# A change to a kernel

A Trainium2 kernel in raw Bass. Each change is traced through the code before it is run; then its result is given, and at the end why.

## The inputs

From the reference program:

~~~python
kernel_name = 'mk_prb_d4_jaxref_r8_629be7'
~~~

The reference program's inputs, by name, type and shape:

~~~text
L0_attn_x: float32 [4, 256, 512]
L0_attn_wq: float32 [512, 512]
L0_attn_wk: float32 [512, 512]
L0_attn_wv: float32 [512, 512]
L0_attn_wo: float32 [512, 512]
L0_ffn_gate_qweight: int32 [64, 1376]
L0_ffn_gate_scales: float32 [4, 1376]
L0_ffn_gate_qzeros: int32 [4, 172]
L0_ffn_gate_g_idx: int32 [512]
L0_ffn_up_qweight: int32 [64, 1376]
L0_ffn_up_scales: float32 [4, 1376]
L0_ffn_up_qzeros: int32 [4, 172]
L0_ffn_up_g_idx: int32 [512]
L0_ffn_down_qweight: int32 [172, 512]
L0_ffn_down_scales: float32 [10, 512]
L0_ffn_down_qzeros: int32 [10, 64]
L0_ffn_down_g_idx: int32 [1376]
L1_attn_w_qkv: float32 [768, 512]
L1_attn_b_qkv: float32 [768]
L1_attn_w_o: float32 [512, 512]
L1_attn_b_o: float32 [512]
L1_ffn_W_gate: float32 [1376, 512]
L1_ffn_W_up: float32 [1376, 512]
L1_ffn_W_down: float32 [512, 1376]
L2_attn_Wq: float32 [512, 4096]
L2_attn_bq: float32 [4096]
L2_attn_Wk: float32 [512, 4096]
L2_attn_bk: float32 [4096]
L2_attn_Wv: float32 [512, 4096]
L2_attn_bv: float32 [4096]
L2_attn_Wo: float32 [4096, 512]
L2_attn_bo: float32 [512]
L2_attn_gq: float32 [4096]
L2_attn_gk: float32 [4096]
L2_ffn_w1: float32 [1376, 512]
L2_ffn_w3: float32 [1376, 512]
L2_ffn_w2: float32 [512, 1376]
L2_ffn_lora_A1: float32 [16, 512]
L2_ffn_lora_B1: float32 [1376, 16]
L2_ffn_lora_A3: float32 [16, 512]
L2_ffn_lora_B3: float32 [1376, 16]
L2_ffn_lora_A2: float32 [16, 1376]
L2_ffn_lora_B2: float32 [512, 16]
L3_attn_wq_w: float32 [512, 512]
L3_attn_wq_b: float32 [512]
L3_attn_wk_w: float32 [16, 512]
L3_attn_wk_b: float32 [16]
L3_attn_wv_w: float32 [16, 512]
L3_attn_wv_b: float32 [16]
L3_attn_wo_w: float32 [512, 512]
L3_attn_wo_b: float32 [512]
L3_ffn_w1: float32 [1792, 512]
L3_ffn_w1_scale: float32 [14, 4]
L3_ffn_w3: float32 [1792, 512]
L3_ffn_w3_scale: float32 [14, 4]
L3_ffn_w2: float32 [512, 1792]
L3_ffn_w2_scale: float32 [4, 14]
~~~

## The kernel

This version passes the check below. Parts that the changes do not touch are left out, as marked.

~~~python
from contextlib import ExitStack
import numpy as np
import concourse.bass as bass
from concourse import mybir
P = 128
BATCH, SEQ, D = 4, 256, 512
TOK = BATCH * SEQ
HALF = 512
NH = TOK // HALF
KT = D // P
SLOTS = 4
HEADS, HD = 32, 16
HPC = P // HD
QC = HEADS // HPC
VW = HD + 1
KV1 = 8
PACK = 8
# ... lines 18 to 24 left out
RANK = 16
# ... lines 26 to 61 left out
    half = ang[:, np.arange(P) % (HD // 2)].T
# ... lines 63 to 69 left out
class Signal:
    def __init__(self, sem):
        self.sem = sem
        self.count = 1
    def reserve(self, n):
        base = self.count
# ... lines 76 to 82 stand in the diff
        def sb(name, shape, dt=F32):
            return ctx.enter_context(nc.sbuf_tensor(name, shape, dt))
        signals = []
        def sig(name):
            signals.append(Signal(ctx.enter_context(nc.semaphore(name))))
            return signals[-1]
# ... lines 89 to 101 left out
        xT = sb("xT", [P, KT, TOK])
        xn_hi = sb("xn_hi", [P, KT, TOK], F32R)
        xn_lo = sb("xn_lo", [P, KT, TOK], F32R)
# ... lines 105 to 108 left out
        def arena(*tensors):
            with ExitStack() as own:
                made = [own.enter_context(nc.sbuf_tensor(n, s, *(dt or [F32]))) for n, s, *dt in tensors]
            assert nc.sbuf_base == arena_at
            return made
        F11, F14 = -(-F0 // P), F3 // P
        x_nat, = arena(("x_nat", [P, TOK // P, D]))
        cen, sq, inv = arena(("cen", [P, KT, TOK]), ("sq", [P, KT, TOK]), ("inv", [P, TOK]))
        ROWS_DOWN = slice(64, 64 + GROUPS_DOWN)
        h0_hi, h0_lo, sgf0, hot, hot_d, packed, zero, scale, deq = arena(
            ("h0_hi", [P, F11, TOK], F32R), ("h0_lo", [P, F11, TOK], F32R), ("sgf0", [P, 2, NH, HALF]),
            ("hot", [P, F0]), ("hot_d", [P, F0]), ("packed", [P, F0 // PACK], I32),
# ... lines 121 to 129 stand in the diff
            ("at_q", [P, QC, TOK]), ("at_k", [P, QC, TOK]), ("at_v", [P, QC, TOK]),
            ("at_val", [P, TOK // P, QC, HPC, VW]), ("at_km", [P, 2, HPC, SEQ]), ("at_qs", [P, QC, SEQ]),
            ("at_p", [P, 3, 512]), ("at_pt", [P, 2, 512]), ("at_on", [P, 2, 2, P]),
            ("at_lo", [P, QC, TOK], F32R), ("at_small", [P, 64]))
# ... lines 134 to 142 left out
            ("wo_nat", [P, KT, GRP2 * P]), ("wo_hi", [P, KT, GRP2 * P], F32R), ("wo_lo", [P, KT, GRP2 * P], F32R),
            ("small2", [P, 4, 8]))
        bank = [ctx.enter_context(nc.psum_tensor(f"bank{i}", [P, 512], F32)) for i in range(8)]
        turn_bank = [bank[0], bank[1]]
        acc = [[bank[2], bank[3]], [bank[4], bank[5]]]
        qk_dram = nc.dram_tensor("qk_scratch", (H2, 2, P, TOK), F32).ap()
        phase = ctx.enter_context(nc.semaphore("phase"))
        x_in = sig("x_in")
        cst_in = sig("cst_in")
        tables_in = sig("tables_in")
        cols_in = sig("cols_in")
        adapters_in = sig("adapters_in")
        cleared = sig("cleared")
        loaded = [sig(f"loaded{j}") for j in range(SLOTS)]
# ... lines 157 to 169 left out
        out_read = sig("out_read")
        step_a = sig("step_a")
        step_b = sig("step_b")
        step_c = sig("step_c")
        step_d = sig("step_d")
        step_e = sig("step_e")
# ... lines 176 to 183 left out
        ot_ready = sig("ot_ready")
        ot_hi = sig("ot_hi")
        ot_lo = sig("ot_lo")
        km_made = sig("km_made")
# ... lines 188 to 193 stand in the diff
        sq_done = sig("sq_done")
        raw_done = [sig("raw_q_done"), sig("raw_k_done")]
        ssq_done = sig("ssq_done")
        qk_in = [sig(f"qk_in{j}") for j in range(2)]
# ... lines 198 to 208 left out
        def loop(eng, n, body):
            if n > 2:
                with eng.Fori(0, n) as it:
                    body(it)
# ... lines 213 to 222 stand in the diff
        def join(sp, stage):
            sp.wait_ge(phase, 4 * (STAGES.index(stage) + 1))
        def bcast(ap, n):
            return ap.unsqueeze(1).broadcast_to([ap.shape[0], n, ap.shape[1]])
        def tail_bcast(ap, n):
            return ap.unsqueeze(2).broadcast_to([ap.shape[0], ap.shape[1], n])
        def at(half):
            return slice(half * HALF, (half + 1) * HALF)
# ... lines 231 to 248 left out
        def sp_slot(sp, s, i):
            if isinstance(i, int) and i < SLOTS or s.mode == "direct":
                sp.wait_ge(lo.sem, s.lo0 + before(i, SLOTS))
            elif s.mode == "dequant":
                sp.wait_ge(centred.sem, s.cen0 + before(i, SLOTS))
            else:
                sp.wait_ge(turned.sem, s.turned0 + before(i, SLOTS))
        def pool_scale(pool, s, i, j, w, factors):
            pool.wait_ge(loaded[j].sem, loaded_count(s, i, j))
            v = nat[:, j, 0:w].rearrange("p (k c) -> p k c", c=P)
            nc.gpsimd.tensor_tensor(v, v, tail_bcast(factors, P), ALU.mult).then_inc(scaled.sem, 1)
        def pe_turn(pe, s, i, j, views):
# ... lines 261 to 265 left out
            for k, v in enumerate(views):
                rows, width = v.shape[0], v.free_size()
                mm = nc.tensor.transpose(turn_bank[j % 2][0:width, k * P:k * P + rows], v, ident[0:rows, 0:rows])
            mm.then_inc(turned.sem, 1)
        def pe_spread(pe, s, i, j, g, hots, first, kts, cols):
            pe.wait_ge(dequant.sem, s.deq0 + before(i, 2))
            for k, (kt, rows) in enumerate(kts):
                for b, table in ((turn_bank[j % 2], zero), (bank[6 + j % 2], scale)):
                    n = cols.stop - cols.start if isinstance(cols, slice) else P
                    mm = nc.tensor.matmul(b[0:rows, k * P:k * P + n], hots[g, first + kt * P:first + kt * P + rows],
                                          table[g, cols], start=True, stop=True)
            mm.then_inc(turned.sem, 1)
# ... lines 278 to 301 left out
        def act_hi(act, s, i, j, parts):
            if s.mode == "direct":
                act.wait_ge(loaded[j].sem, loaded_count(s, i, j))
                act.wait_ge(used.sem, s.used0 + before(i, SLOTS))
# ... lines 306 to 313 left out
        def dve_lo(dve, s, i, j, parts):
            dve.wait_ge(hi.sem, s.hi0 + i + 1)
            src = chunk_source(s, j)
# ... lines 317 to 326 stand in the diff
                                              start=first and k == 0 and x == 0,
                                              stop=last and more is None and k == len(rows) - 1 and x == 2)
                if more is not None:
                    mm = nc.tensor.matmul(to[half][:, :], *more(half), start=False, stop=True)
                if last and half == 0:
                    mm.then_inc(half0.sem, 1)
            mm.then_inc(used.sem, 1)
# ... lines 334 to 338 left out
        def xn(k, half):
# ... lines 340 to 343 left out
        def sp_start(sp):
            def get(into, dst, src):
                sp.dma_start(dst, src, allow_slow_non_contiguous=True).then_inc(into.sem, 16)
                into.count += 16
# ... lines 348 to 357 left out
        def sp_columns(sp):
            def get(dst, src):
                sp.dma_start(dst, src, allow_slow_non_contiguous=True).then_inc(cols_in.sem, 16)
                cols_in.count += 16
            b = t["L1_attn_b_qkv"]
            for kv in range(KV1):
                rows = slice(kv * HD, (kv + 1) * HD)
# ... lines 365 to 377 left out
            for n, name in enumerate(("w1", "w3")):
                get(wscale[:, n, :, :], t[f"L3_ffn_{name}_scale"].rearrange("(o n) k -> o n k", o=1)
                    .broadcast_to([P, F14, KT]))
            get(wscale2[:, :, :], t["L3_ffn_w2_scale"].rearrange("(o n) k -> o n k", o=1)
                .broadcast_to([P, KT, F14]))
# ... lines 383 to 398 stand in the diff
                ins = nc.vector.memset(x[:, :], 0.0)
            ins.then_inc(cleared.sem, 1)
            dve.wait_ge(cst_in.sem, cst_in.count)
# ... lines 402 to 416 stand in the diff
            return s
        def pe_end(pe, s):
            for n in range(TOK // P):
                if n >= 2:
                    pe.wait_ge(out_read.sem, s.out0 + n - 1)
                for k in range(KT):
                    mm = nc.tensor.transpose(turn_bank[n % 2][:, k * P:(k + 1) * P],
                                             xT[:, k, n * P:(n + 1) * P], ident)
                mm.then_inc(step_a.sem, 1)
        def dve_end(dve, s):
            for n in range(TOK // P):
                dve.wait_ge(step_a.sem, s.a0 + n + 1)
                nc.vector.tensor_copy(x_nat[:, n, :], turn_bank[n % 2][:, :]).then_inc(out_read.sem, 1)
        def sp_end(sp, s):
            for n in range(TOK // P):
                sp.wait_ge(out_read.sem, s.out0 + n + 1)
                sp.dma_start(out_rows[:, n, :], x_nat[:, n, :]).then_inc(io.sem, 16)
            sp.wait_ge(io.sem, io.count + 16 * (TOK // P))
        def plan_end():
            s = Stage()
            s.out0, s.a0 = out_read.reserve(TOK // P), step_a.reserve(TOK // P)
            return s
# ... lines 439 to 484 stand in the diff
            s.nf, s.width, s.gate, s.up, s.h, s.sg, s.hf = nf, width, gate, up, h, sgf[:, 0], sgf[:, 1]
            s.spread, s.adapters, s.scales = spread, adapters, scales
            s.half00 = half0.reserve(2 * nf)
            s.gate0, s.up0 = gate_read.reserve(2 * nf), up_read.reserve(2 * nf)
# ... lines 489 to 492 left out
        def up_rounds(eng, s, ahead, work, opening, lead=LEAD):
# ... lines 494 to 512 left out
        def sp_up(sp, s, opening=False):
            def load(i, j, ft):
# ... lines 515 to 524 left out
                else:
                    rows = up_cols(s, ft)
                    n = rows.stop - rows.start if isinstance(rows, slice) else P
                    sp.dma_start(nat[0:n, j, :], w[rows, :]).then_inc(loaded[j].sem, 16)
            up_rounds(sp, s, load, lambda i, j, ft: None, opening, LEAD_LOAD)
        def pe_up(pe, s, opening=False):
# ... lines 531 to 536 left out
            def work(i, j, ft):
                pe.wait_ge((gate_read, up_read)[j % 2].sem, (s.gate0, s.up0)[j % 2] + 2 * ft)
                more = None
                if s.adapters:
# ... lines 541 to 547 stand in the diff
                for half in range(NH):
                    if j % 2 == 0:
                        if half == 0:
                            act.wait_ge(half0.sem, s.half00 + i + 1)
                            act.wait_ge(up_read.sem, s.up0 + 2 * ft)
                        else:
                            act.wait_ge(used.sem, s.used0 + i + 1)
                        nc.scalar.activation(s.sg[:, half, :], acc[0][half][:, :], ACT.Silu).then_inc(gate_read.sem, 1)
                    else:
                        act.wait_ge(up_read.sem, s.up0 + 2 * ft + half + 1)
                        nc.scalar.activation(s.h[0][:, bass.ds(ft, 1), at(half)].rearrange("p o c -> p (o c)"),
                                             s.hf[:, half, :], ACT.Copy).then_inc(h_hi_done.sem, 1)
# ... lines 560 to 607 left out
        def sp_proj(sp, s, opening=False):
# ... lines 609 to 613 left out
        def pe_proj(pe, s, opening=False):
# ... lines 615 to 617 left out
                elif s.mode != "direct":
                    pe_turn(pe, s, i, j, c["views"](j))
            def work(i, j, c):
# ... lines 621 to 627 stand in the diff
                eng.wait_ge(half0.sem, s.half00 + tile + 1)
            else:
                eng.wait_ge(used.sem, s.used0 + i + 1)
        def act_proj(act, s, opening=False):
            def work(i, j, c):
                if s.engine != "act" or not c["last"]:
                    return
                for half in range(NH):
# ... lines 636 to 638 left out
                    nc.scalar.activation(dst, acc[c["tile"] % 2][half][0:n, :], ACT.Identity,
                                         bias=0.0 if b is None else b, scale=factor).then_inc(out_read.sem, 1)
            proj_order(s, lambda i, j, c: act_hi(act, s, i, j, c["parts"]), work, opening)
        def dve_proj(dve, s, opening=False):
# ... lines 643 to 646 left out
            def work(i, j, c):
                if s.engine != "dve" or not c["last"]:
                    return
                for half in range(NH):
# ... lines 651 to 657 left out
                    ins.then_inc(out_read.sem, 1)
# ... lines 659 to 663 left out
        def nat_views(n, rows=P, last=P):
# ... lines 665 to 675 left out
        def down_chunks(w, width, scales=None, more=None):
            found = []
            nf = -(-width // P)
            for m in range(-(-w.shape[0] // P)):
                for kts in split_kts(nf):
                    a, b = kts[0] * P, min((kts[-1] + 1) * P, width)
                    last = b - kts[-1] * P
                    n = len(kts)
                    r = min(P, w.shape[0] - m * P)
                    c = dict(loads=[(slot(slice(0, r), slice(0, b - a)), w[m * P:m * P + r, a:b])],
                             parts=whole(n, last), rows=[P] * (n - 1) + [last], views=nat_views(n, last=last),
                             first=a == 0, last=b == width, k0=kts[0], tile=m)
# ... lines 688 to 693 left out
        def packed_down_chunks(w, width):
# ... lines 695 to 697 left out
            for m in range(KT):
                for kts in split_kts(nf):
                    n = len(kts)
                    last = min(P, width - kts[-1] * P)
# ... lines 702 to 712 left out
                    found.append(dict(loads=loads, parts=whole(n, last), rows=[P] * (n - 1) + [last],
                                      kts=[(k, P if k < kts[-1] else last) for k in kts],
                                      cols=slice(m * P, (m + 1) * P), first=kts[0] == 0,
                                      last=kts[-1] == nf - 1, k0=kts[0], tile=m))
            return found
        def dve_tables(dve, s):
            def chain(ins):
                s.count += 1
                ins.then_inc(step_b.sem, 1)
                dve.wait_ge(step_b.sem, s.count)
# ... lines 723 to 752 left out
        def pe_prep(pe, s):
            for n, (x, c, half) in enumerate(s.tiles):
                if n >= 2:
                    pe.wait_ge(step_b.sem, s.b0 + n - 1)
                r = s.rope[2]
                nc.tensor.matmul(turn_bank[n % 2][:, :], cst[:, r:r + P], x[:, c, at(half)], start=True, stop=True)\
                  .then_inc(step_a.sem, 1)
            for n in range(2 * s.n_v):
                if n >= 2:
                    pe.wait_ge(v_copied.sem, s.vc0 + n - 1)
                for j in range(4):
                    tt = 4 * (n % 2) + j
                    mm = nc.tensor.transpose(bank[2 + n % 2][:, j * P:(j + 1) * P],
                                             at_v[:, n // 2, tt * P:(tt + 1) * P], ident)
                mm.then_inc(v_ready.sem, 1)
# ... lines 768 to 807 left out
        def pe_att(pe, s):
            def body(b):
# ... lines 810 to 824 left out
                def turns(n):
# ... lines 826 to 828 left out
                    for j in range(4):
                        mm = nc.tensor.transpose(bank[3 + n % 2][:, j * P:(j + 1) * P],
                                                 at_p[:, n % 3, j * P:(j + 1) * P], ident)
                    mm.then_inc(pt_ready.sem, 1)
                def values(n):
# ... lines 834 to 839 left out
                    for x in range(nh):
                        for kb in range(qt + 1):
                            j = x * (qt + 1) + kb
                            v = at_val[:, bass.ds(2 * b + kb, 1), c if s.n_v > 1 else 0, h + x, :]
                            mm = nc.tensor.matmul(o[:, qt, h + x, :], at_pt[:, n % 2, j * P:(j + 1) * P],
                                                  v.rearrange("p o d -> p (o d)"), start=kb == 0, stop=kb == qt)
                    mm.then_inc(pv_done.sem, 1)
                def turn_out(c):
                    pe.wait_ge(o_normed.sem, s.on + QC * b + c + 1)
                    pe.wait_ge(ot_lo.sem, s.tl + QC * b + c)
                    for qt in range(2):
                        mm = nc.tensor.transpose(bank[7][:, qt * P:(qt + 1) * P], at_on[:, c % 2, qt, :], ident)
# ... lines 852 to 865 left out
        def dve_att(dve, s):
            def body(b):
# ... lines 868 to 878 left out
                def norm(c):
# ... lines 880 to 947 left out
        def sp_qk2(sp, s, opening=False):
# ... lines 949 to 1096 left out
        def pe_att2(pe, s):
# ... lines 1098 to 1110 left out
            def values(g, n):
# ... lines 1112 to 1118 left out
                for k in (2 * part, 2 * part + 1):
                    for y, (a, w) in enumerate(((xn_hi, w_hi), (xn_lo, w_hi), (xn_hi, w_lo))):
                        mm = nc.tensor.matmul(bank[3][:, :], a[:, k, tt * P:(tt + 1) * P], w[:, k, :],
                                              start=k == 0 and y == 0, stop=k == KT - 1 and y == 2)
                mm.then_inc((v_half, v_ready)[part].sem, 1)
            def turns(g, n):
# ... lines 1125 to 1128 left out
                for kb in range(2):
                    for qt in range(2):
                        mm = nc.tensor.transpose(bank[2][:, kb * SEQ + qt * P:kb * SEQ + (qt + 1) * P],
                                                 p2[:, n % 4, qt, kb * P:(kb + 1) * P], ident)
                mm.then_inc(pt_ready.sem, 1)
            def project(g, n):
# ... lines 1135 to 1144 left out
                for k in (2 * part, 2 * part + 1):
                    for y, (w, o) in enumerate(((wo_hi, o2_hi), (wo_hi, o2_lo), (wo_lo, o2_hi))):
                        mm = nc.tensor.matmul(bank[6 + m % 2][:, :], w[:, m, k * P:(k + 1) * P], o[:, half, k, :],
# ... lines 1148 to 1150 left out
            def outputs(g, n):
# ... lines 1152 to 1158 left out
                for kb in range(2):
                    mm = nc.tensor.matmul(bank[4 + n % 2][:, 0:SEQ], val2[:, half, 2 * b + kb, x * HD2:(x + 1) * HD2],
# ... lines 1161 to 1240 left out
        def dve_att2(dve, s):
            def norm(g, n):
# ... lines 1243 to 1271 left out
            def split(hi_sem, count, hi_part, lo_part, src, lo_sem):
                dve.wait_ge(hi_sem, count)
                nc.vector.tensor_tensor(lo_part, src, hi_part.bitcast(F32), ALU.subtract).then_inc(lo_sem, 1)
# ... lines 1275 to 1305 left out
        def pool_att2(pool, s):
            def scale_qk(g, e):
                q = 8 * g + e
                pool.wait_ge(qk_in[e % 2].sem, s.qi[e % 2] + 64 * g + 16 * (e // 2 + 1))
                half, _, _ = place(2 * e)
                v = qk_raw[:, e % 2, :, :]
                nc.gpsimd.tensor_tensor(v, v, rms[:, :, at(half)], ALU.mult).then_inc(qk_scaled.sem, 1)
            def split_qk(g, e):
                pool.wait_ge(qk_hi_done.sem, s.qh + 8 * g + e + 1)
                nc.gpsimd.tensor_tensor(qk_lo[:, e % 2, :, :], qk_raw[:, e % 2, :, :], qk_hi[:, e % 2, :, :].bitcast(F32),
                                        ALU.subtract).then_inc(qk_lo_done.sem, 1)
# ... lines 1317 to 1323 left out
        def sp_adapters(sp):
            sp.wait_ge(cleared.sem, 3)
            for dst, name in ((b13[0:RANK, 0:F0], "B1"), (b13[32:32 + RANK, 0:F0], "B3"), (b2[:, :], "B2")):
                sp.dma_start(dst, t[f"L2_ffn_lora_{name}"].rearrange("o r -> r o"), allow_slow_non_contiguous=True)\
                  .then_inc(adapters_in.sem, 16)
                adapters_in.count += 16
        def pool_adapters(pool):
            nc.gpsimd.memset(b13[:, :], 0.0).then_inc(cleared.sem, 1)
# ... lines 1332 to 1387 left out
        norms = []
        norms.append(plan_norm())
        up0 = plan_up(F0, "dequant", PACK, t["L0_ffn_gate_qweight"], t["L0_ffn_up_qweight"], (h0_hi, h0_lo), sgf0)
        down0 = plan_proj(packed_down_chunks(t["L0_ffn_down_qweight"], F0), "dequant", KT, h_of((h0_hi, h0_lo)), "dve")
        in0 = plan_proj(qkv0(), "turn", 3 * QC, rhs_xn, "act")
        prep0 = plan_prep((C_COS0, C_SIN0, C_ROT0), QC, QC)
        att0 = plan_att(QC, QC)
        wo0 = plan_proj(wo(t["L0_attn_wo"]), "turn", KT, rhs_out, "dve")
        norms.append(plan_norm())
        up1 = plan_up(F0, "turn", 1, t["L1_ffn_W_gate"], t["L1_ffn_W_up"], (h1_hi, h1_lo), sgf1)
        down1 = plan_proj(down_chunks(t["L1_ffn_W_down"], F0), "turn", KT, h_of((h1_hi, h1_lo)), "dve")
        in1 = plan_proj(qkv1(), "turn", QC + 2, rhs_xn, "act")
        prep1 = plan_prep((C_COS1, C_SIN1, C_ROT1), 1, 1)
        att1 = plan_att(1, 1)
        wo1 = plan_proj(wo(t["L1_attn_w_o"], bias1, True), "turn", KT, rhs_out, "dve")
        norms.append(plan_norm())
        low_in = plan_proj(adapter_chunks(), "turn", 1, rhs_xn, "act")
        up2 = plan_up(F0, "turn", 1, t["L2_ffn_w1"], t["L2_ffn_w3"], (h2_hi, h2_lo), sgf2, adapters=True)
        low_down = plan_proj(adapters_down(), "turn", 1, h_of((h2_hi, h2_lo)), "act")
        down2 = plan_proj(down_chunks(t["L2_ffn_w2"], F0, more=lambda m: lambda half: (
            b2[:, m * P:(m + 1) * P], low[0:RANK, at(half)])), "turn", KT, h_of((h2_hi, h2_lo)), "dve")
        qk2 = plan_qk2()
        rms2 = plan_rms()
        att2 = plan_att2()
        norms.append(plan_norm())
        up3 = plan_up(F3, "scaled", 1, t["L3_ffn_w1"], t["L3_ffn_w3"], (h3_hi, h3_lo), sgf3, scales=wscale)
        down3 = plan_proj(down_chunks(t["L3_ffn_w2"], F3, scales=wscale2), "scaled", KT, h_of((h3_hi, h3_lo)), "dve")
        in3 = plan_proj(qkv3(), "turn", QC + 2, rhs_xn, "act")
        prep3 = plan_prep(None, 1, 1)
# ... lines 1417 to 1422 stand in the diff
            sp_start(sp)
            sp_up(sp, up0, True)
            sp_columns(sp)
            sp_up(sp, up0)
            sp_proj(sp, down0, True)
            sp_proj(sp, down0)
            sp_proj(sp, in0, True)
            sp_proj(sp, in0)
            sp_proj(sp, wo0, True)
# ... lines 1432 to 1437 stand in the diff
            sp_proj(sp, in1)
# ... lines 1439 to 1446 stand in the diff
            sp_proj(sp, low_down, True)
            sp_proj(sp, low_down)
            sp_proj(sp, down2, True)
            sp_proj(sp, down2)
# ... lines 1451 to 1459 left out
            sp_proj(sp, in3)
            sp_proj(sp, wo3, True)
            sp_proj(sp, wo3)
            sp_end(sp, end)
        @block.tensor
        def _(pe):
# ... lines 1466 to 1472 stand in the diff
            barrier(pe, "up0")
            pe_proj(pe, down0)
            pe_proj(pe, in0, True)
            barrier(pe, "down0")
# ... lines 1477 to 1479 left out
            barrier(pe, "prep0")
            pe_att(pe, att0)
            pe_proj(pe, wo0, True)
            barrier(pe, "att0")
            pe_proj(pe, wo0)
# ... lines 1485 to 1491 stand in the diff
            pe_proj(pe, down1)
            pe_proj(pe, in1, True)
            barrier(pe, "down1")
# ... lines 1495 to 1497 left out
            barrier(pe, "prep1")
            pe_att(pe, att1)
            pe_proj(pe, wo1, True)
            barrier(pe, "att1")
            pe_proj(pe, wo1)
# ... lines 1503 to 1509 stand in the diff
            pe_up(pe, up2)
            pe_proj(pe, low_down, True)
            barrier(pe, "up2")
            pe_proj(pe, low_down)
            pe_proj(pe, down2, True)
            barrier(pe, "low_down")
            pe_proj(pe, down2)
            pe_qk2(pe, qk2, True)
            barrier(pe, "down2")
            pe_qk2(pe, qk2)
            barrier(pe, "qk2")
            pe_rms(pe, rms2)
            barrier(pe, "rms2")
            pe_att2(pe, att2)
# ... lines 1524 to 1530 stand in the diff
            pe_proj(pe, down3)
            pe_proj(pe, in3, True)
            barrier(pe, "down3")
# ... lines 1534 to 1536 left out
            barrier(pe, "prep3")
            pe_att(pe, att3)
            pe_proj(pe, wo3, True)
            barrier(pe, "att3")
            pe_proj(pe, wo3)
            barrier(pe, "wo3")
            pe_end(pe, end)
# ... lines 1544 to 1553 stand in the diff
            barrier(act, "up0")
            act_proj(act, down0)
            act_proj(act, in0, True)
            barrier(act, "down0")
            act_proj(act, in0)
            barrier(act, "in0")
            barrier(act, "prep0")
            act_att(act, att0)
            act_proj(act, wo0, True)
            barrier(act, "att0")
            act_proj(act, wo0)
            act.wait_ge(cols_in.sem, cols_in.count)
# ... lines 1566 to 1572 stand in the diff
            act_proj(act, down1)
            act_proj(act, in1, True)
            barrier(act, "down1")
            act_proj(act, in1)
            barrier(act, "in1")
            barrier(act, "prep1")
            act_att(act, att1)
            act_proj(act, wo1, True)
            barrier(act, "att1")
            act_proj(act, wo1)
# ... lines 1583 to 1589 stand in the diff
            act_up(act, up2)
            act_proj(act, low_down, True)
            barrier(act, "up2")
            act_proj(act, low_down)
            act_proj(act, down2, True)
            barrier(act, "low_down")
            act_proj(act, down2)
            act_qk2(act, qk2, True)
            barrier(act, "down2")
            act_qk2(act, qk2)
            barrier(act, "qk2")
            act_rms(act, rms2)
            barrier(act, "rms2")
            act_att2(act, att2)
# ... lines 1604 to 1610 stand in the diff
            act_proj(act, down3)
            act_proj(act, in3, True)
            barrier(act, "down3")
            act_proj(act, in3)
            barrier(act, "in3")
            barrier(act, "prep3")
            act_att(act, att3)
            act_proj(act, wo3, True)
            barrier(act, "att3")
            act_proj(act, wo3)
            barrier(act, "wo3")
# ... lines 1622 to 1631 stand in the diff
            barrier(dve, "up0")
            dve_proj(dve, down0)
            dve_proj(dve, in0, True)
            barrier(dve, "down0")
# ... lines 1636 to 1638 left out
            barrier(dve, "prep0")
            dve_att(dve, att0)
            dve_proj(dve, wo0, True)
            barrier(dve, "att0")
            dve_proj(dve, wo0)
# ... lines 1644 to 1650 stand in the diff
            dve_proj(dve, down1)
            dve_proj(dve, in1, True)
            barrier(dve, "down1")
# ... lines 1654 to 1656 left out
            barrier(dve, "prep1")
            dve_att(dve, att1)
            dve_proj(dve, wo1, True)
            barrier(dve, "att1")
            dve_proj(dve, wo1)
# ... lines 1662 to 1668 stand in the diff
            barrier(dve, "low_in")
            dve_up(dve, up2)
            dve_proj(dve, low_down, True)
            barrier(dve, "up2")
            dve_proj(dve, low_down)
            dve_proj(dve, down2, True)
            barrier(dve, "low_down")
            dve_proj(dve, down2)
            dve_qk2(dve, qk2, True)
            barrier(dve, "down2")
            dve_qk2(dve, qk2)
            barrier(dve, "qk2")
            dve_rms(dve, rms2)
            barrier(dve, "rms2")
            dve_att2(dve, att2)
# ... lines 1684 to 1690 stand in the diff
            dve_proj(dve, down3)
            dve_proj(dve, in3, True)
            barrier(dve, "down3")
# ... lines 1694 to 1696 left out
            barrier(dve, "prep3")
            dve_att(dve, att3)
            dve_proj(dve, wo3, True)
            barrier(dve, "att3")
            dve_proj(dve, wo3)
            barrier(dve, "wo3")
            dve_end(dve, end)
            barrier(dve, "end")
        @block.gpsimd
        def _(pool):
            for x in signals:
# ... lines 1708 to 1714 stand in the diff
            pool_proj(pool, down0)
            barrier(pool, "down0")
            pool_proj(pool, in0)
            barrier(pool, "in0")
            pool_prep(pool, prep0)
            barrier(pool, "prep0")
            pool_att(pool, att0)
            barrier(pool, "att0")
# ... lines 1723 to 1729 stand in the diff
            barrier(pool, "down1")
            pool_proj(pool, in1)
            barrier(pool, "in1")
            pool_prep(pool, prep1)
            barrier(pool, "prep1")
            pool_att(pool, att1)
            barrier(pool, "att1")
# ... lines 1737 to 1744 stand in the diff
            barrier(pool, "up2")
            pool_proj(pool, low_down)
            barrier(pool, "low_down")
            pool_proj(pool, down2)
            barrier(pool, "down2")
            pool_qk2(pool, qk2)
            barrier(pool, "qk2")
            barrier(pool, "rms2")
            pool_att2(pool, att2)
# ... lines 1754 to 1760 stand in the diff
            pool_proj(pool, down3)
            barrier(pool, "down3")
            pool_proj(pool, in3)
            barrier(pool, "in3")
            pool_prep(pool, prep3)
            barrier(pool, "prep3")
            pool_att(pool, att3)
            barrier(pool, "att3")
            pool_proj(pool, wo3)
            barrier(pool, "wo3")
            barrier(pool, "end")
# ... lines 1772 to 1783 left out
~~~

## The check

Each version is built for the chip and then run in the instruction-level simulator with its race detector on. The run must end, and the outputs must be finite and agree with the reference within bounds. A version can fail by a data race, a semaphore race, a deadlock, NaN or inf, wrong values, a read of memory that it has not written, or a refusal by the build. The simulator fills memory that was never written with NaN and refuses most reads of bytes that still belong to an earlier tile.

## Change 1, to the kernel above

~~~diff
--- before.py
+++ after.py
@@ -76,7 +76,7 @@
         self.count += n
         return base
 class Stage:
-    pass
+    norm = None
 def build(nc, t, out):
     ctx = ExitStack()
     with ctx:
@@ -121,9 +121,9 @@
             ("zero", [P, F0]), ("scale", [P, F0]), ("deq", [P, 2, D]))
         h1_hi, h1_lo, sgf1 = arena(
             ("h1_hi", [P, F11, TOK], F32R), ("h1_lo", [P, F11, TOK], F32R), ("sgf1", [P, 2, NH, HALF]))
-        h2_hi, h2_lo, sgf2, b13, b13s, low, b2 = arena(
+        h2_hi, h2_lo, sgf2, b13s, low, _, b13, b2 = arena(
             ("h2_hi", [P, F11, TOK], F32R), ("h2_lo", [P, F11, TOK], F32R), ("sgf2", [P, 2, NH, HALF]),
-            ("b13", [48, F11 * P]), ("b13s", [48, SLOTS, P]), ("low", [48, TOK]), ("b2", [RANK, D]))
+            ("b13s", [48, SLOTS, P]), ("low", [48, TOK]), ("pad2", [P, 3 * TOK]), ("b13", [48, F11 * P]), ("b2", [RANK, D]))
         h3_hi, h3_lo, sgf3 = arena(
             ("h3_hi", [P, F14, TOK], F32R), ("h3_lo", [P, F14, TOK], F32R), ("sgf3", [P, 2, NH, HALF]))
         at_q, at_k, at_v, at_val, at_km, at_qs, at_p, at_pt, at_on, at_lo, at_small = arena(
@@ -188,6 +188,7 @@
         qs_made = sig("qs_made")
         stored = [sig(f"stored{j}") for j in range(SLOTS)]
         norm_done = sig("norm_done")
+        xn_done = [sig("xn0_done"), sig("xn1_done")]
         v_ready = sig("v_ready")
         v_copied = sig("v_copied")
         small = sig("small")
@@ -213,10 +214,10 @@
             else:
                 for it in range(n):
                     body(it)
-        STAGES = ["start", "norm0", "up0", "down0", "in0", "prep0", "att0", "wo0",
-                  "norm1", "up1", "down1", "in1", "prep1", "att1", "wo1",
-                  "norm2", "low_in", "up2", "low_down", "down2", "qk2", "rms2", "att2",
-                  "norm3", "up3", "down3", "in3", "prep3", "att3", "wo3", "end"]
+        STAGES = ["start", "up0", "down0", "in0", "prep0", "att0", "wo0",
+                  "up1", "down1", "in1", "prep1", "att1", "wo1",
+                  "low_in", "up2", "low_down", "down2", "qk2", "rms2", "att2",
+                  "up3", "down3", "in3", "prep3", "att3", "wo3", "end"]
         def barrier(eng, stage):
             eng.drain().then_inc(phase, 1)
             eng.wait_ge(phase, 4 * (STAGES.index(stage) + 1))
@@ -317,10 +318,12 @@
             for r, c in parts:
                 ins = nc.vector.tensor_tensor(w_lo[r, j, c], src[r, c], w_hi[r, j, c].bitcast(F32), ALU.subtract)
             ins.then_inc(lo.sem, 1)
-        def pe_chunk(pe, s, i, j, rows, rhs, to, first=True, last=True, more=None):
+        def pe_chunk(pe, s, i, j, rows, rhs, to, first=True, last=True, more=None, norm=None):
             pe.wait_ge(lo.sem, s.lo0 + i + 1)
             for half in range(NH):
                 for k, n in enumerate(rows):
+                    if norm is not None:
+                        pe.wait_ge(xn_done[half].sem, norm.xn0[half] + k + 1)
                     r_hi, r_lo = rhs(k, half)
                     for x, (w, r) in enumerate(((w_hi, r_hi), (w_hi, r_lo), (w_lo, r_hi))):
                         mm = nc.tensor.matmul(to[half][:, :], w[0:n, j, k * P:(k + 1) * P], r,
@@ -383,16 +386,16 @@
         def pe_start(pe, s):
             pe.wait_ge(cst_in.sem, cst_in.count)
             pe.wait_ge(x_in.sem, x_in.count)
-            for k in range(KT):
-                for half in range(NH):
-                    n = NH * k + half
+            for half in range(NH):
+                for k in range(KT):
+                    n = KT * half + k
                     if n >= 2:
                         pe.wait_ge(out_read.sem, s.out0 + n - 1)
                     for j in range(4):
                         mm = nc.tensor.transpose(turn_bank[n % 2][:, j * P:(j + 1) * P],
                                                  x_nat[:, 4 * half + j, k * P:(k + 1) * P], ident)
                     mm.then_inc(step_a.sem, 1)
-        def dve_start(dve, s):
+        def dve_start(dve):
             nc.vector.memset(eps[:, 0:1], LN_EPS)
             nc.vector.memset(eps[:, 1:2], RMS_EPS)
             for x in (hot, zero, scale):
@@ -402,15 +405,15 @@
             dve.wait_ge(tables_in.sem, tables_in.count)
             dve_tables(dve, tables_up)
             dve_tables(dve, tables_down)
-            for k in range(KT):
-                for half in range(NH):
-                    n = NH * k + half
-                    dve.wait_ge(step_a.sem, s.a0 + n + 1)
-                    nc.vector.tensor_copy(xT[:, k, at(half)], turn_bank[n % 2][:, :]).then_inc(out_read.sem, 1)
-        def act_start(act):
+        def act_start(act, s):
             act.wait_ge(cst_in.sem, cst_in.count)
             nc.scalar.activation(ident16[:, :], ident, ACT.Copy)
             nc.scalar.activation(mask16[:, :], cst[:, C_MASK:C_MASK + P], ACT.Copy)
+            for half in range(NH):
+                for k in range(KT):
+                    n = KT * half + k
+                    act.wait_ge(step_a.sem, s.a0 + n + 1)
+                    nc.scalar.activation(xT[:, k, at(half)], turn_bank[n % 2][:, :], ACT.Copy).then_inc(out_read.sem, 1)
         def plan_start():
             s = Stage()
             s.out0, s.a0 = out_read.reserve(KT * NH), step_a.reserve(KT * NH)
@@ -439,46 +442,54 @@
         def plan_norm():
             s = Stage()
             s.a0, s.b0, s.c0, s.d0, s.e0 = (x.reserve(n) for x, n in (
-                (step_a, 4), (step_b, 2), (step_c, 4), (step_d, 4), (step_e, 2)))
+                (step_a, 2 * NH), (step_b, NH * KT), (step_c, NH * (KT + 1)), (step_d, NH * (KT + 1)), (step_e, NH * KT)))
+            s.xn0 = [x.reserve(KT) for x in xn_done]
             return s
+        TILES = [(half, k) for half in range(NH) for k in range(KT)]
         def pe_norm(pe, s):
             mean = cst[:, C_MEAN:C_MEAN + P]
             for half in range(NH):
                 for k in range(KT):
                     mm = nc.tensor.matmul(acc[0][half][:, :], mean, xT[:, k, at(half)], start=k == 0, stop=k == KT - 1)
                 mm.then_inc(step_a.sem, 1)
+            for n, (half, k) in enumerate(TILES):
+                pe.wait_ge(step_c.sem, s.c0 + n + 1)
+                mm = nc.tensor.matmul(acc[1][half][:, :], mean, sq[:, k, at(half)], start=k == 0, stop=k == KT - 1)
+                if k == KT - 1:
+                    mm.then_inc(step_a.sem, 1)
+        def dve_norm(dve, s):
+            for half, k in TILES:
+                dve.wait_ge(step_a.sem, s.a0 + half + 1)
+                nc.vector.tensor_tensor(cen[:, k, at(half)], xT[:, k, at(half)], acc[0][half][:, :], ALU.subtract)\
+                  .then_inc(step_b.sem, 1)
             for half in range(NH):
-                pe.wait_ge(step_c.sem, s.c0 + half + 1)
+                dve.wait_ge(step_c.sem, s.c0 + NH * KT + half + 1)
+                nc.vector.reciprocal(inv[:, at(half)], inv[:, at(half)]).then_inc(step_d.sem, 1)
+                dve.wait_ge(step_d.sem, s.d0 + (KT + 1) * half + 1)
                 for k in range(KT):
-                    mm = nc.tensor.matmul(acc[1][half][:, :], mean, sq[:, k, at(half)], start=k == 0, stop=k == KT - 1)
-                mm.then_inc(step_a.sem, 1)
-        def dve_norm(dve, s):
+                    nc.vector.tensor_tensor(cen[:, k, at(half)], cen[:, k, at(half)], inv[:, at(half)], ALU.mult)\
+                      .then_inc(step_d.sem, 1)
+                if half == 0:
+                    low_norm(dve, s, half)
+        def low_norm(eng, s, half):
+            for k in range(KT):
+                eng.wait_ge(step_e.sem, s.e0 + KT * half + k + 1)
+                (nc.vector, nc.gpsimd)[half].tensor_tensor(xn_lo[:, k, at(half)], cen[:, k, at(half)],
+                                                           xn_hi[:, k, at(half)].bitcast(F32), ALU.subtract)\
+                    .then_inc(xn_done[half].sem, 1)
+        def act_norm(act, s):
+            for n, (half, k) in enumerate(TILES):
+                act.wait_ge(step_b.sem, s.b0 + n + 1)
+                nc.scalar.activation(sq[:, k, at(half)], cen[:, k, at(half)], ACT.Square).then_inc(step_c.sem, 1)
             for half in range(NH):
-                dve.wait_ge(step_a.sem, s.a0 + half + 1)
-                nc.vector.tensor_tensor(cen[:, :, at(half)], xT[:, :, at(half)], bcast(acc[0][half][:, :], KT),
-                                        ALU.subtract).then_inc(step_b.sem, 1)
-            for half in range(NH):
-                dve.wait_ge(step_c.sem, s.c0 + 2 + half + 1)
-                nc.vector.reciprocal(inv[:, at(half)], inv[:, at(half)]).then_inc(step_d.sem, 1)
-                dve.wait_ge(step_d.sem, s.d0 + 2 * half + 1)
-                nc.vector.tensor_tensor(cen[:, :, at(half)], cen[:, :, at(half)], bcast(inv[:, at(half)], KT),
-                                        ALU.mult).then_inc(step_d.sem, 1)
-        def act_norm(act, s):
-            for half in range(NH):
-                act.wait_ge(step_b.sem, s.b0 + half + 1)
-                nc.scalar.activation(sq[:, :, at(half)], cen[:, :, at(half)], ACT.Square).then_inc(step_c.sem, 1)
-            for half in range(NH):
-                act.wait_ge(step_a.sem, s.a0 + 2 + half + 1)
+                act.wait_ge(step_a.sem, s.a0 + NH + half + 1)
                 nc.scalar.activation(inv[:, at(half)], acc[1][half][:, :], ACT.Sqrt, bias=eps[:, 0:1])\
                   .then_inc(step_c.sem, 1)
-            for half in range(NH):
-                act.wait_ge(step_d.sem, s.d0 + 2 * half + 2)
-                nc.scalar.activation(xn_hi[:, :, at(half)], cen[:, :, at(half)], ACT.Copy).then_inc(step_e.sem, 1)
+            for half, k in TILES:
+                act.wait_ge(step_d.sem, s.d0 + (KT + 1) * half + k + 2)
+                nc.scalar.activation(xn_hi[:, k, at(half)], cen[:, k, at(half)], ACT.Copy).then_inc(step_e.sem, 1)
         def pool_norm(pool, s):
-            for half in range(NH):
-                pool.wait_ge(step_e.sem, s.e0 + half + 1)
-                nc.gpsimd.tensor_tensor(xn_lo[:, :, at(half)], cen[:, :, at(half)], xn_hi[:, :, at(half)].bitcast(F32),
-                                        ALU.subtract)
+            low_norm(pool, s, 1)
         def plan_up(width, mode, dmas, gate, up, h, sgf, spread=None, adapters=False, scales=None):
             nf = -(-width // P)
             s = plan_chunks(2 * nf, mode, dmas)
@@ -541,7 +552,7 @@
                     pe.wait_ge(small.sem, s.small0 + i + 1)
                     r = slice(32 * (j % 2), 32 * (j % 2) + RANK)
                     more = lambda half: (b13s[r, j, :], low[r, at(half)])
-                pe_chunk(pe, s, i, j, [P] * KT, xn, acc[j % 2], more=more)
+                pe_chunk(pe, s, i, j, [P] * KT, xn, acc[j % 2], more=more, norm=s.norm if j == 0 else None)
             up_rounds(pe, s, ahead, work, opening)
         def act_up(act, s, opening=False):
             def work(i, j, ft):
@@ -621,7 +632,7 @@
                 if c["first"] and c["tile"] >= 2:
                     pe.wait_ge(out_read.sem, s.out0 + 2 * (c["tile"] - 1))
                 pe_chunk(pe, s, i, j, c["rows"], lambda k, half: s.rhs(c["k0"] + k, half, c["rows"][k]),
-                         acc[c["tile"] % 2], c["first"], c["last"], c.get("more"))
+                         acc[c["tile"] % 2], c["first"], c["last"], c.get("more"), s.norm if i == 0 else None)
             proj_order(s, ahead, work, opening)
         def sums_ready(eng, s, i, tile, half):
             if half == 0:
@@ -1417,6 +1428,8 @@
         att3 = plan_att(1, 1)
         wo3 = plan_proj(wo(t["L3_attn_wo_w"], bias3), "turn", KT, rhs_out, "dve")
         end = plan_end()
+        for n, first in enumerate((up0, up1, low_in, up3)):
+            first.norm = norms[n]
         block = ctx.enter_context(nc.Block())
         @block.sync
         def _(sp):
@@ -1432,6 +1445,7 @@
             sp_proj(sp, wo0)
             sp_up(sp, up1, True)
             sp_up(sp, up1)
+            sp_adapters(sp)
             sp_proj(sp, down1, True)
             sp_proj(sp, down1)
             sp_proj(sp, in1, True)
@@ -1439,8 +1453,6 @@
             sp_proj(sp, wo1, True)
             sp_proj(sp, wo1)
             sp_proj(sp, low_in, True)
-            join(sp, "wo1")
-            sp_adapters(sp)
             sp_proj(sp, low_in)
             sp_up(sp, up2, True)
             sp_up(sp, up2)
@@ -1466,7 +1478,6 @@
             pe_start(pe, start)
             barrier(pe, "start")
             pe_norm(pe, norms[0])
-            barrier(pe, "norm0")
             pe_up(pe, up0, True)
             pe_up(pe, up0)
             pe_proj(pe, down0, True)
@@ -1485,7 +1496,6 @@
             pe_up(pe, up1, True)
             barrier(pe, "wo0")
             pe_norm(pe, norms[1])
-            barrier(pe, "norm1")
             pe_up(pe, up1)
             pe_proj(pe, down1, True)
             barrier(pe, "up1")
@@ -1503,7 +1513,6 @@
             pe_proj(pe, low_in, True)
             barrier(pe, "wo1")
             pe_norm(pe, norms[2])
-            barrier(pe, "norm2")
             pe_proj(pe, low_in)
             pe_up(pe, up2, True)
             barrier(pe, "low_in")
@@ -1524,7 +1533,6 @@
             pe_up(pe, up3, True)
             barrier(pe, "att2")
             pe_norm(pe, norms[3])
-            barrier(pe, "norm3")
             pe_up(pe, up3)
             pe_proj(pe, down3, True)
             barrier(pe, "up3")
@@ -1544,10 +1552,9 @@
             barrier(pe, "end")
         @block.scalar
         def _(act):
-            act_start(act)
+            act_start(act, start)
             barrier(act, "start")
             act_norm(act, norms[0])
-            barrier(act, "norm0")
             act_up(act, up0, True)
             act_up(act, up0)
             act_proj(act, down0, True)
@@ -1566,7 +1573,6 @@
             act_up(act, up1, True)
             barrier(act, "wo0")
             act_norm(act, norms[1])
-            barrier(act, "norm1")
             act_up(act, up1)
             act_proj(act, down1, True)
             barrier(act, "up1")
@@ -1583,7 +1589,6 @@
             act_proj(act, low_in, True)
             barrier(act, "wo1")
             act_norm(act, norms[2])
-            barrier(act, "norm2")
             act_proj(act, low_in)
             act_up(act, up2, True)
             barrier(act, "low_in")
@@ -1604,7 +1609,6 @@
             act_up(act, up3, True)
             barrier(act, "att2")
             act_norm(act, norms[3])
-            barrier(act, "norm3")
             act_up(act, up3)
             act_proj(act, down3, True)
             barrier(act, "up3")
@@ -1622,10 +1626,9 @@
             barrier(act, "end")
         @block.vector
         def _(dve):
-            dve_start(dve, start)
+            dve_start(dve)
             barrier(dve, "start")
             dve_norm(dve, norms[0])
-            barrier(dve, "norm0")
             dve_up(dve, up0, True)
             dve_up(dve, up0)
             dve_proj(dve, down0, True)
@@ -1644,7 +1647,6 @@
             dve_up(dve, up1, True)
             barrier(dve, "wo0")
             dve_norm(dve, norms[1])
-            barrier(dve, "norm1")
             dve_up(dve, up1)
             dve_proj(dve, down1, True)
             barrier(dve, "up1")
@@ -1662,7 +1664,6 @@
             dve_proj(dve, low_in, True)
             barrier(dve, "wo1")
             dve_norm(dve, norms[2])
-            barrier(dve, "norm2")
             dve_proj(dve, low_in)
             dve.wait_ge(adapters_in.sem, adapters_in.count)
             dve_up(dve, up2, True)
@@ -1684,7 +1685,6 @@
             dve_up(dve, up3, True)
             barrier(dve, "att2")
             dve_norm(dve, norms[3])
-            barrier(dve, "norm3")
             dve_up(dve, up3)
             dve_proj(dve, down3, True)
             barrier(dve, "up3")
@@ -1708,7 +1708,6 @@
                 pool.sem_inc(x.sem, 1)
             barrier(pool, "start")
             pool_norm(pool, norms[0])
-            barrier(pool, "norm0")
             pool_up(pool, up0, True)
             pool_up(pool, up0)
             barrier(pool, "up0")
@@ -1723,7 +1722,7 @@
             pool_proj(pool, wo0)
             barrier(pool, "wo0")
             pool_norm(pool, norms[1])
-            barrier(pool, "norm1")
+            pool_adapters(pool)
             pool_up(pool, up1)
             barrier(pool, "up1")
             pool_proj(pool, down1)
@@ -1737,8 +1736,6 @@
             pool_proj(pool, wo1)
             barrier(pool, "wo1")
             pool_norm(pool, norms[2])
-            pool_adapters(pool)
-            barrier(pool, "norm2")
             pool_proj(pool, low_in)
             barrier(pool, "low_in")
             pool_up(pool, up2)
@@ -1754,7 +1751,6 @@
             pool_up(pool, up3, True)
             barrier(pool, "att2")
             pool_norm(pool, norms[3])
-            barrier(pool, "norm3")
             pool_up(pool, up3)
             pool_proj(pool, down3, True)
             barrier(pool, "up3")
~~~

### Trace

1. Hunks in order.
 - `Stage` gains `norm = None`.
 - The h2 arena is reordered: `b13s`, `low`, a new `pad2`, then `b13` and `b2`.
 - New semaphores `xn_done[0]` and `xn_done[1]`.
 - `STAGES` loses `norm0` to `norm3`.
 - `pe_chunk` gains `norm` and waits on `xn_done`.
 - `pe_start` goes half-major. The copies `turn_bank` to `xT` move from Vector to Scalar.
 - `plan_norm` and the four norm bodies are split per (half, k). Vector makes `xn_lo` half 0, GpSimd half 1.
 - `pe_up` passes the norm at `j == 0`, `pe_proj` at `i == 0`.
 - Four stages get `first.norm`.
 - `sp_adapters` moves to after `sp_up(sp, up1)` and loses its `join`. `pool_adapters` moves to after norm 1.
 - The norm barriers go from PE, ACT, DVE and Pool.

2. Barrier arithmetic. Each barrier waits for `4 * (STAGES.index(stage) + 1)`. The diff removes four barriers from each of PE, ACT, DVE and Pool, which are exactly the four deleted names. Index order still matches program order: `start` needs 4, `up0` needs 8. The only printed `join` removed names `wo1`, which still exists. The counts agree.

3. Start. `TILES`-like order is n = 4*half + k. PE at n=0 and 1 does not wait. At n=2 it waits `out0 + 1`, and at n=7 `out0 + 6`, which is Scalar copy 5 complete, the previous reader of `turn_bank[1]`. Scalar waits `a0 + n + 1` before each copy. The eight increments match `reserve(KT * NH)`. Could GpSimd's initial `sem_inc` mislead a wait? If it is late, the same threshold needs one more real increment, which is stricter. Scalar may read PSUM and write SBUF, and `xT` is read only after barrier `start`. Vector reads no `turn_bank` here in the printed part. `dve_tables` is mostly left out, but its printed `chain` uses `step_b`, not `step_a` or `out_read`.

4. Norm counts, half 0 and 1, with bases written as zero.
 - `step_a`: PE means give 1, 2; the square sums give 3, 4. Scalar's Sqrt waits `NH + half + 1` = 3, 4. Reserved 4.
 - `step_b`: eight subtractions; Scalar's squares wait 1 to 8.
 - `step_c`: squares 1 to 8, Sqrt 9 and 10. PE waits 1 to 8; Vector's reciprocal waits 9, 10. Reserved 2*5 = 10.
 - `step_d`: half 0 gives reciprocal 1, products 2 to 5; half 1 gives 6, then 7 to 10. Vector waits 1 and 6 on its own reciprocal. Scalar waits `5*half + k + 2`: 2, 5 at k=3, 7, 10. Reserved 10.
 - `step_e`: eight; Vector waits 1 to 4, GpSimd 5 to 8.
 Every count closes.

5. Hazards inside the norm. The in-place product of `cen` follows the squares' reads, because `step_c` at 9 comes after all eight squares on Scalar. Vector's own earlier write of `cen` is ordered through `step_b`, Scalar and `step_c`, so the stale read the Trainium skill warns of on the Vector engine (its DRAIN section) does not arise. `inv` is written by the reciprocal and read only after the `step_d` wait. GpSimd reads `cen` and `xn_hi` half 1 in SBUF only, after `step_e`, and Scalar's wait on `step_d` covers the product.

6. PSUM banks in the norm. Means use banks 2, 3; square sums banks 4, 5. While PE writes bank 3, Vector reads bank 2. While Scalar reads bank 4 for Sqrt, PE may write bank 5. A collision per the PSUM page needs the same bank and quadrant, so these are apart. The opening of up0 uses `turn_bank` and banks 6, 7 in `pe_spread`, also apart.

7. Cycle check. Scalar does all squares, both Sqrts, then `xn_hi`. The half 1 Sqrt needs only Vector's subtractions, which precede its reciprocals. Vector's `low_norm` for half 0 waits `step_e` 1 to 4, needing `step_d` 2 to 5, already issued. Then Vector goes on to half 1, and Scalar's half 1 copies follow. No cycle.

8. Is `xn` complete when PE reads it? Base of `xn_done` is 1 after the initial increment. Chunk 0, half 0, k=0 waits 2 on `xn_done[0]`; k=3 waits 5; half 1 does the same on `xn_done[1]`. Each increment sits on the `xn_lo` write, which followed `step_e` for `xn_hi` of that tile. Later chunks follow on PE. For later norms the base advances by 4. In `up2` the norm is `None`, but `low_in` chunk 0 and barrier `low_in` come first; the body of `adapter_chunks` is left out, so whether its first chunk covers all four k is not seen. `first.norm` for up0, up1, low_in, up3 matches norms 0 to 3, assigned before the engine blocks are built.

9. Banks after the removed barrier. Chunk 0 writes banks 2, 3 with `start`. Vector's reads of them precede the squares that PE already waited for. Chunk 1 writes banks 4, 5; Scalar's Sqrt reads precede every `xn_done`, waited in chunk 0.

10. Arena overlay after the removed barrier. `cen` 16384, `sq` 16384, `inv` 4096: bytes 0 to 36864. Taking F11 = 11 from its name (F0 is left out), `h_hi` spans 0 to 45056, so `h_hi` tile 0 lands on `cen` k=0. Can Scalar write it while GpSimd still reads `cen` half 1? The write waits `up_read` of round 0, which needs chunk 1, behind chunk 0 half 1 and its wait for `xn_done[1]` at 5. Ordered. The early write is Silu after `half0`, possible before GpSimd ends: it goes to `sgf` at 90112, beyond 36864. Likewise `low` in stage `low_in` sits at 100352.

11. Adapters moved early; do they survive attention 1? New offsets: `sgf2` ends 98304, `b13s` 100352, `low` 104448, `pad2` 116736, `b13` to 122368, `b2` to 124416. Attention: q, k, v 49152; `at_val` 17408 to 66560; `at_km` 82944; `at_qs` 87040; `at_p` 93184; `at_pt` 97280; `at_on` 99328; `at_lo` 115712; `at_small` 115968. `b13` begins 768 bytes above. The h1 arena ends at 98304, and the norm 2 buffers at 36864. No overwrite.

12. Who last used those bytes? The tables and `deq` of the h0 arena, in up0 and down0. GpSimd reaches the memset after barrier `wo0`. SP waits `cleared` at 3: initial 1, `dve_start` 2, `pool_adapters` 3. So the DMAs, `b2` included, are ordered behind `down0`. SP stalls there only after all up1 loads are issued, and GpSimd's memset comes before `pool_up`. No cycle. Vector's wait on `adapters_in` before `dve_up(up2)` stays, and its count is built in the sync block first.

13. Space. The h3 arena is 2*57344 + 8192 = 122880, and the h0 arena is 98304 + 4096 + about 16.5 bytes per unit of F0. The h2 arena at 124416 falls below h0 if F0 is about 1336 or more. F0 is left out; F11 = 11 allows 1281 to 1408, so any excess over h0 would be under 1 KiB. The total cannot be formed.

14. `b2` now ends at 124416 while the opening of `qk2` precedes barrier `down2`. `sp_qk2` and the att2 arena are left out, so an early load over `b2` cannot be checked from the printed lines.

15. Weighing. No printed line gives a fault. The riskiest new access is Scalar's `h_hi` write over `cen` without a norm barrier, closed by `pe.wait_ge(xn_done[half].sem, norm.xn0[half] + k + 1)` ahead of chunk 1. The second is `b13` held through attention, closed by `pad2`. The remaining doubt is the left-out qk2 prefetch. The forecast is a pass.

Verdict before the run: it passes the check (chance of passing: 85 in 100).

### Result

The version failed with a semaphore race.

~~~text
SemaphoreRace: Activation (I-9661) waits for semaphore $125 step_a >= 2, which can be met by Pool (I-15353) (incremented it to 1), PE (I-1207) (incremented it to 2) and also by PE (I-1207) (incremented it to 2), PE (I-1211) (incremented it to 3): on hardware the wait may pass after either.
~~~

## Trying a fix

Scalar's first wait in `act_start` is `step_a` >= `a0 + 1` = 2. It counts GpSimd's initial `sem_inc` (1) plus PE's first increment I-1207, or, if GpSimd is late, I-1207 and I-1211. Nothing orders I-15353 before that wait or the PE increments: `cst_in` precedes `step_a` in `signals`. Moving the copies to Scalar set this off: Vector first ran `dve_tables`, whose `chain` waits on `step_b`, likely counting GpSimd's `step_b` increment, issued after `step_a`'s. Scalar must follow GpSimd's `step_a` increment. `xn_done[0]` is created later and otherwise rises only after barrier `start`, so waiting for 1 there suffices. It also orders GpSimd's earlier `out_read` increment before Scalar's copies, curing the same gap in PE's `out_read` waits.

~~~diff
--- before.py
+++ after.py
@@ -407,4 +407,5 @@
             dve_tables(dve, tables_down)
         def act_start(act, s):
+            act.wait_ge(xn_done[0].sem, 1)
             act.wait_ge(cst_in.sem, cst_in.count)
             nc.scalar.activation(ident16[:, :], ident, ACT.Copy)
~~~

After the new wait, GpSimd's increments of `out_read` and `step_a` are always counted, so each threshold in the start copies has one meaning. The wait itself is met by GpSimd alone, because Vector's `xn_done[0]` increments lie behind barrier `start`. GpSimd waits for nothing before its loop, so no cycle arises, and no count changes. What remains is a fault the first message may have hidden, such as the unseen `qk2` prefetch over `b2`. Chance of passing: 83 in 100.

The patched version passed the check.

The pass bears out the missing order as the fault; the patched version was not run on a chip. The added wait cures it by a true order, and keeps all of change 1. It gives up only that Scalar's start could precede GpSimd's `xn_done[0]` increment. "Scalar must follow" is too strong: PE held by the same wait before its first transpose would also do. What `chain` counts remains a guess at left-out lines. The wait in the message is Scalar's first on `step_a`; its first wait in `act_start` was on `cst_in`. The "same gap" in PE's `out_read` waits is not in the message and does not follow from the code. Even without the patch, Scalar's second copy needs either GpSimd's `step_a` increment, issued after its `out_read` one, or PE's third transpose group, which comes after PE's first `out_read` wait.

## Why change 1 failed

The deciding rule is the message's: no wait may be one that different sets of increments can meet. An increment that the wait did not count is safe when it is ordered after the wait, or after the increments that the wait counted. I-1211 follows I-1207, but nothing put it after the wait or after Pool's I-15353. An increment is also safe once it is ordered before the wait, which then always counts it; the patch does this for Pool's.

By the code a chip would not be harmed here. Both ways to 2 include the first transpose group, which the copy needs. A late Pool increment only delays the wait. By the same reading the patch changes no value on a chip; it only removes the second way to meet the wait. No chip run shows this.

The trace in hindsight. Step 3 went wrong. It asked "Could GpSimd's initial `sem_inc` mislead a wait?" and closed with "which is stricter". That argument holds for the data, but the check also fails a wait that different increments can meet, and step 3 had just described one. It never asked what orders Pool's increment before Scalar's first wait on `step_a`, or before PE's increments.

Step 3 also noted that `dve_tables` uses `step_b` and treated this as harmless. It did not see that moving the copies off Vector leaves that wait behind. Step 15's "No printed line gives a fault" is therefore false.

The counts of step 4 and the bank separation of step 6 hold. The doubt in step 14 about the qk2 prefetch was no fault under this check, since the patched version keeps those lines and passes.

To carry over. When waits move to another engine and semaphores get a starting increment from a third one, check what orders that increment before the new engine's first wait on each semaphore, or before the other increments that could meet that wait in its place. Showing that a late increment only delays the wait clears the data, not the semaphore-race check.
